# A change to a kernel

A Trainium2 kernel in raw Bass. Each change is traced through the code before it is run; then its result is given, and at the end why.

## The inputs

The reference program's inputs, by name, type and shape:

~~~text
L0_attn_hidden_states: float32 [1, 4096, 256]
L0_attn_position_embeddings: float32 [25, 256]
L0_attn_Wq: float32 [256, 256]
L0_attn_Wk: float32 [256, 256]
L0_attn_Wv: float32 [256, 256]
L0_attn_Wpost: float32 [256, 256]
L0_attn_Wrel: float32 [256, 256]
L0_attn_per_dim_scale: float32 [32]
L0_ffn_norm_weight: float32 [256]
L0_ffn_router_weight: float32 [8, 256]
L0_ffn_gate_up_weight: float32 [8, 1408, 256]
L0_ffn_down_weight: float32 [8, 256, 704]
L0_ffn_residual_alpha: float32 []
~~~

## The kernel

This version passes the check below. Parts that the changes do not touch are left out, as marked.

~~~python
from contextlib import ExitStack
import numpy as np
import concourse.bass as bass
from concourse import mybir
ALU = mybir.AluOpType
ACT = mybir.ActivationFunctionType
F32 = mybir.dt.float32
F32R = mybir.dt.float32r
I32 = mybir.dt.int32
AX_X = mybir.AxisListType.X
P = 128
T, D = 4096, 256
KD = D // P
H, DH = 8, 32
HM = 5
HC = P // DH
CHUNK, PAST = 12, 12
CTX = CHUNK + PAST
NPOS = CTX + 1
SOFTCAP = 50.0
Q_SCALE = DH ** -0.5 / np.log(2.0)
K_SCALE = np.log(1.0 + np.e) / np.log(2.0)
LN_EPS, RMS_EPS = 1e-5, 1e-6
GB = 9
GQ = GB * CHUNK
GK = GQ + PAST
NWIN = 3
NG = -(-(-(-T // CHUNK)) // GB)
LASTT = T - (NG - 1) * GQ
NODD, NEVEN = GB // 2, GB - GB // 2
HK = GK // 2
ORDER = list(range(-1, GB, 2)) + list(range(0, GB, 2))
HV = DH + 1
E, HID = 8, 704
TT = T // P
NB = (2 * T + E * (P - 1)) // P
NB_MIN = 2 * T // P
HALF = HID // 2
HCH = -(-HID // P)
HIDP = HCH * P
GU_COLS = KD * 2 * HID
WC = GU_COLS + HCH * D
NRING = 3
HI, LO = 0, 1
PASSES = ((HI, HI), (HI, LO), (LO, HI))
REST = HID - (HCH - 1) * P
NPC = 4
PC = WC // NPC
NST = 4
NXG = 5
NXW = 7
LPE = 2 * NPC
PCS = 2 * NPC
TB = 8
NSTEP = 5
OOB = 2 * T
ALPHA_LO, ALPHA_HI = -0.5, 2.0
C_ID, C_TRI, C_ONE, C_IOTA = 0, P, 2 * P, 3 * P
C_MASK = 4 * P
C_TOK = C_MASK + GQ
C_OOB = C_TOK + TT
C_BLK = C_OOB + 1
C_EXP = C_BLK + NB
C_IN = C_EXP + E
C_OUT = C_IN + GK
NC = C_OUT + GK
def constants():
    c = np.zeros((P, NC), np.float32)
    p = np.arange(P)
    c[:, C_ID:C_ID + P] = np.eye(P)
    c[:, C_TRI:C_TRI + P] = p[:, None] < p[None, :]
    c[:, C_ONE:C_ONE + P] = 1.0
    c[:, C_IOTA:C_IOTA + P] = p[None, :]
    blk = np.repeat(ORDER, CHUNK)
    before = blk[PAST:][None, :] - blk[:, None]
    c[:GK, C_MASK:C_MASK + GQ] = (before >= 0) & (before <= 1)
# ... lines 77 to 80 left out
    row = (blk + 1) * CHUNK + np.tile(np.arange(CHUNK), GB + 1)
    c[row, C_IN + np.arange(GK)] = 1.0
    c[np.arange(GK), C_OUT + np.roll(row, -PAST)] = 1.0
    return c
def program(nc, x, pos_t, wq, wk, wv, wpost, wrel, dim_scale, norm_w, router_t, w_raw, alpha, const_d,
            xn_d, nrm_d, bd_d, w_split, out):
    with ExitStack() as ctx:
        cursor = [-(-nc.sbuf_base // 32) * 32]
        def sb(name, shape, dt=F32, at=None):
            n = 4 * int(np.prod(shape[1:]))
            if at is None:
                at = cursor[0]
                cursor[0] += -(-n // 32) * 32
            return nc.alloc_sbuf_tensor_at(name, shape, dt, offset=at)
        def sem(name):
            return ctx.enter_context(nc.semaphore(name))
        psum = ctx.enter_context(nc.psum_tensor("psum", [P, 8, 512], F32))
        const = sb("const", [P, NC])
        att_w = sb("att_w", [P, 2, KD, D])
        WQ, WK = range(2)
        vp_w = sb("vp_w", [P, 2, 2, KD, D], F32R)
        WV, WP = range(2)
        rel_bd = sb("rel_bd", [P, KD, HC, NPOS])
        q_scale = sb("q_scale", [P, 8])
        gat_i = sb("gat_i", [P, NB], I32)
        sca_i = sb("sca_i", [P, NB], I32)
        slot_w = sb("slot_w", [P, NB])
        blk_slot = sb("blk_slot", [1, NB], I32)
        blk_load = sb("blk_load", [1, NB], I32)
        first_blk = sb("first_blk", [1, E], I32)
        in_use = sb("in_use", [1, 2], I32)
        xg = sb("xg", [P, NXG, D])
        ident = const[:, C_ID:C_ID + P]
        tri = const[:, C_TRI:C_TRI + P]
        ones = const[:, C_ONE:C_ONE + P]
        iota = const[:, C_IOTA:C_IOTA + P]
        mask = const[0:GK, C_MASK:C_MASK + GQ]
        perm_in = const[0:GK, C_IN:C_IN + GK]
        perm_out = const[0:GK, C_OUT:C_OUT + GK]
        ring_at = cursor[0]
        w_ring = sb("w_ring", [P, NRING, 2, WC], F32R)
        raw_at = cursor[0]
        raw = sb("raw", [P, NST, PC])
        vp_raw = sb("vp_raw", [P, 2, KD, D], at=raw_at)
        xn_all = sb("xn_all", [P, TT, D], at=ring_at)
        x_all = sb("x_all", [P, TT, D], at=ring_at + 2 * 2 * WC * 4)
        spare = sb("spare", [P, 15, D])
        def tile8(i):
            return spare[:, i, :].rearrange("p (t e) -> p t e", e=E)
        sizes = dict(win=(NWIN + 1) * D, xnT=2 * KD * GK, qT=4 * KD * GQ, kT=4 * KD * GK, bd=2 * H * NPOS,
                     shb=2 * H * CTX, rep=H * GK, v1=5 * H * HV, ex=2 * H * GQ, xw=NXW * D, o=D, res=2 * D)
        arena_at = cursor[0]
        arena = sb("arena", [P, sum(sizes.values())])
        at, off = {}, 0
        for name, n in sizes.items():
            at[name] = arena[:, off:off + n]
            off += n
        win = at["win"].rearrange("p (b d) -> p b d", b=NWIN + 1)
        xw = at["xw"].rearrange("p (b d) -> p b d", b=NXW)
        xnT = at["xnT"].rearrange("p (b k n) -> p b k n", b=2, k=KD)
        qT = at["qT"].rearrange("p (b k n) -> p b k n", b=4, k=KD)
        kT = at["kT"].rearrange("p (b k n) -> p b k n", b=4, k=KD)
        v1 = at["v1"].rearrange("p (b h n) -> p b h n", b=5, h=H)
        bd = at["bd"].rearrange("p (b n h) -> p b n h", b=2, h=H)
        spread = at["rep"].rearrange("p (h a r n) -> p h a r n", h=H, a=2, n=CHUNK)
        shifted = at["shb"].rearrange("p (b a n h) -> p b a n h", b=2, h=H, a=2)
        ex = at["ex"].rearrange("p (b h n) -> p b h n", b=2, h=H)
        o_sb = at["o"].rearrange("p (h n) -> p h n", h=H)
        res = at["res"].rearrange("p (b d) -> p b d", b=2)
        xv = sb("xv", [P, 2, KD, GK], F32R)
        oT_hi = sb("oT_hi", [P, KD, GK], F32R)
        oT_lo = sb("oT_lo", [P, KD, GK], F32R)
        xT = sb("xT", [P, 2, 2, KD, P], F32R, at=arena_at)
        hT = sb("hT", [P, 2, 2, HCH, P], F32R, at=arena_at + 4 * 4 * KD * P)
        assert 4 * KD * P + 4 * HCH * P <= sum(list(sizes.values())[:list(sizes).index("rep")])
        sg = spare[:, 0:6, :].rearrange("p t n -> p (t n)")[:, 0:2 * HID].rearrange("p (b n) -> p b n", b=2)
        hb = spare[:, 6:12, :].rearrange("p t n -> p (t n)")[:, 0:2 * HIDP].rearrange("p (b n) -> p b n", b=2)
        y = spare[:, 12:14, :]
        mv = sb("mv", [P, TT, 2])
        st6 = spare[:, 13, 0:TT * 6].rearrange("p (t n) -> p t n", n=6)
        small = sb("small", [P, 8, TT])
        e8 = sb("e8", [P, 8, E])
        e8i = sb("e8i", [P, 3, E], I32)
        sl_i = sb("sl_i", [P, 4, TT], I32)
        al = sb("al", [P, 2])
        be = spare[0:1, 0:3, :].rearrange("p a n -> p (a n)")[:, 0:NB * E].rearrange("p (n e) -> p n e", e=E)
        bef = sb("bef", [1, 4, NB])
        rden = sb("rden", [P, H])
        tab = spare[:, 13, 0:3 * NB].rearrange("p (a n) -> p a n", n=NB)
        rt_w = sb("rt_w", [P, 2, KD, E])
        nwp = sb("nwp", [P, KD])
        s_tok = sb("s_tok", [P, TT])
        wrel_s = xg[:, 0:2, :]
        pos_s = xg[:, 2, 0:KD * NPOS].rearrange("p (k n) -> p k n", k=KD)
        nrmT = spare[:, 8:10, :].rearrange("p a (k n) -> p a k n", k=KD)
        oh = spare[:, 0:8, :].rearrange("p (b a) n -> p b (a n)", b=2).rearrange("p b (t n) -> p b t n", n=P)
        ohb = [t.rearrange("p a n -> p (a n)")[:, 0:TB * 2 * NB].rearrange("p (t a n) -> p t a n", a=2, n=NB)
               for t in (spare[:, 8:13, :], xg)]
        s_const = sem("s_const")
        s_dim = sem("s_dim")
        s_small = sem("s_small")
        s_attw = sem("s_attw")
        s_vpw = sem("s_vpw")
        s_vph = sem("s_vph")
        s_vpl = sem("s_vpl")
        s_xvl = sem("s_xvl")
        s_oth = sem("s_oth")
        s_x = [sem(f"s_x{i}") for i in range(5)]
        s_raw = [sem(f"s_raw{i}") for i in range(NST)]
        s_hi = sem("s_hi")
        s_spl = sem("s_spl")
        s_wst = [sem(f"s_wst{i}") for i in range(PCS)]
        s_w = sem("s_w")
        s_st = sem("s_st")
        s_rt = sem("s_rt")
        s_sq = sem("s_sq")
        s_xn = sem("s_xn")
# ... lines 198 to 212 left out
        s_ini = sem("s_ini")
        s_win = [sem(f"s_win{i}") for i in range(NWIN + 1)]
        s_xr = [sem(f"s_xr{i}") for i in range(NXW)]
        s_xs = sem("s_xs")
# ... lines 217 to 245 left out
        s_out = [sem(f"s_out{i}") for i in range(2)]
        s_g = [sem(f"s_g{i}") for i in range(NXG)]
        s_xt = sem("s_xt")
        s_xte = sem("s_xte")
# ... lines 250 to 261 left out
        TPS = 4
        S_L = 3
        S_R = TT // TPS + 2
        S_HOT = S_R + 5
        S_OH = S_R + 11
        NBAT = 2 * TT // TB
        XCH = TT // 4
        X0 = XCH // 2
        PARTS = [(0, X0), (X0, XCH)] + [(i * XCH, (i + 1) * XCH) for i in range(1, TT // XCH)]
        NRT = 4
        def window(g):
            return g % NWIN if g < NG - 1 else NWIN
        def tokens(g):
            return min((g + 1) * GQ, T) - g * GQ
        def stores(g, b):
            return sum(i % 2 == b for i in range(g + 1))
        def piece(n):
            return E - 1 - n // NPC, slice(n % NPC * PC, (n % NPC + 1) * PC)
        def split_slot(e):
            return e if e < NRING else e % 2
        def split_stores(n):
            return sum(piece(m)[0] >= NRING for m in range(n % PCS, n, PCS))
        NSPL = E * NPC
        CHUNKS = [(0, X0), (X0, XCH), (XCH, TT)]
        S_N = 2
        NPS = 4
        XND = XCH + 6
        def normalised(eng, t):
            if t < XND:
                eng.wait_ge(s_xn, t + 1)
            else:
                eng.wait_ge(s_xnd, t - XND + 1)
        def logit_tiles(s):
            first = TPS * (s - 1) if s < S_L else TPS * (s - 2)
            return range(first, first + TPS) if s >= 1 and s != S_L and first < TT else range(0)
        def pieces(s):
            n = s - 4 if s < 8 else s - 6 if s >= 10 else -1
            return range(n, n + 1) if 0 <= n < NSPL else range(0)
        def x_bank(b):
            return {0: 4, 1: 5}.get(b, 7)
        def tile_rows(dram, i):
            first, last = PARTS[i]
            return dram[first * P:last * P, :].rearrange("(t p) d -> p t d", p=P)
        def near_rows(g):
            t0 = g * GQ - PAST if g else 0
            end, rows = g * GQ + GQ, []
            while t0 < end:
                n = min(end, (t0 // P + 1) * P) - t0
                rows.append((t0 // P, t0 % P, t0 - (g * GQ - PAST), n))
                t0 += n
            return rows
        def windows(g):
            return sum(len(near_rows(i)) if i < NWIN else 1 for i in range(g + 1) if window(i) == window(g))
        def stage(eng, blocks, b, work):
            if 0 <= b < NB_MIN:
                work(b)
            elif NB_MIN <= b < NB:
                with eng.If(blocks > b):
                    work(b)
        block = ctx.enter_context(nc.Block())
        @block.sync
        def _(sp):
            def load_part(i):
                first, last = PARTS[i]
                sp.dma_start(x_all[:, first:last, :], tile_rows(x, i)).then_inc(s_x[i], 16)
            load_part(0)
            for i in range(HC):
                sp.dma_start(q_scale[DH * i:DH * (i + 1), 1:2], dim_scale).then_inc(s_dim, 16)
            sp.dma_start(const[:, :], const_d).then_inc(s_const, 16)
            load_part(1)
            for i, w in enumerate((wq, wk)):
# ... lines 333 to 341 left out
            sp.wait_ge(s_ini, 5)
            for g in range(NWIN):
                for tile, first, row, n in near_rows(g):
                    sp.wait_ge(s_xn, tile + 1)
                    sp.dma_start(win[row:row + n, window(g), :], xn_all[first:first + n, tile, :]).then_inc(
                        s_win[window(g)], 16)
            def rows_stored(done, g):
                for i, (first, last) in enumerate(PARTS):
                    if max(g * GQ - PAST, 0) < last * P and (g + 1) * GQ > first * P:
                        sp.wait_ge(done[i], 16)
            def load_window(g):
                b = window(g)
                if b < NWIN:
                    sp.wait_ge(s_t, g - NWIN + 1)
                    sp.wait_ge(s_xs, g - NWIN + 1)
                rows_stored(s_xnst, g)
                sp.dma_start(win[0:PAST + tokens(g), b, :],
                             xn_d[g * GQ - PAST:g * GQ + tokens(g), :]).then_inc(s_win[b], 16)
            def load_x(g):
                if g >= NXW:
                    sp.wait_ge(s_r2, g - NXW + 1)
                sp.dma_start(xw[PAST:PAST + tokens(g), g % NXW, :], x[g * GQ:g * GQ + tokens(g), :]).then_inc(
                    s_xr[g % NXW], 16)
            def flat_out(g):
                sp.wait_ge(s_bde, g + 1)
                sp.dma_start(bd_d[g], bd[0:GQ, g % 2, :, :].rearrange("q n h -> q (n h)")).then_inc(s_bdw[g % 2], 16)
            def shift_in(g):
                b = g % 2
                sp.wait_ge(s_bdw[b], 16 * (g // 2 + 1))
                if g >= 2:
                    sp.wait_ge(s_rep, g - 1)
                src = bd_d[g].rearrange("(n c) f -> n (c f)", c=CHUNK)[:, 0:CHUNK * CTX * H].rearrange(
                    "n (c f) -> n c f", c=CHUNK)
                r, half = NODD * CHUNK, PAST * H
                dst = shifted[:, b, :, :, :].rearrange("q a n h -> q (a n h)")
                sp.dma_start(dst[0:r, 0:half], src[0:NODD, :, half:2 * half]).then_inc(s_band[b], 16)
                sp.dma_start(dst[0:r, half:2 * half], src[0:NODD, :, 0:half]).then_inc(s_band[b], 16)
                sp.dma_start(dst[r:GQ, :], src[NODD:GB]).then_inc(s_band[b], 16)
            def load_expert(e, i):
                sp.wait_ge(s_w, 1 + 16 * ((e - NRING) * LPE + i))
                half, cols = i // NPC, slice(i % NPC * PC, (i % NPC + 1) * PC)
                sp.dma_start(w_ring[:, e % NRING, half, cols].bitcast(F32), w_split[e, :, half, cols]).then_inc(s_w, 16)
            load_x(0)
            load_x(1)
            for s in range(NG + NSTEP):
                if s < NG:
                    flat_out(s)
                if NWIN <= s + 3 < NG:
                    load_window(s + 3)
                if s + 2 < NG:
# ... lines 392 to 411 left out
        def _(pool):
            def normed(t):
                normalised(pool, t)
                pool.tensor_scalar(x_all[:, t, :], xn_all[:, t, :], s_tok[:, t:t + 1], None, ALU.mult).then_inc(s_nrm, 1)
            def add_x(g):
                pool.wait_ge(s_xr[g % NXW], 16 * (g // NXW + 1))
                pool.wait_ge(s_win[window(g)], 16 * windows(g))
                pool.tensor_tensor(xw[0:GK, g % NXW, :], xw[0:GK, g % NXW, :], win[0:GK, window(g), :],
                                   ALU.add).then_inc(s_xs, 1)
            def split(n):
                e, cols = piece(n)
                hi, lo = w_ring[:, split_slot(e), HI, cols], w_ring[:, split_slot(e), LO, cols]
                pool.wait_ge(s_hi, n + 1)
                pool.tensor_tensor(lo, raw[:, n % NST, :], hi.bitcast(F32), ALU.subtract).then_inc(s_spl, 1)
                if e >= NRING:
                    pool.wait_ge(s_spl, n + 1)
                    pool.dma_start(w_split[e, :, :, cols], w_ring[:, split_slot(e), :, cols].bitcast(F32)).then_inc(
                        s_wst[n % PCS], 16)
            def gather(b):
                if b >= NXG:
                    pool.wait_ge(s_xt, b - NXG + 1)
                pool.indirect_dma_start(
                    out=xg[:, b % NXG, :], out_offset=None, in_=nrm_d,
                    in_offset=bass.IndirectOffsetOnAxis(ap=gat_i[:, b:b + 1], axis=0),
                    bounds_check=T - 1, oob_is_err=False).then_inc(s_g[b % NXG], 16)
            pool.memset(win[:, 0, :], 0.0).then_inc(s_ini, 1)
            pool.memset(win[:, NWIN, :], 0.0).then_inc(s_ini, 1)
            pool.memset(v1[:, :, :, DH:HV], 1.0).then_inc(s_ini, 1)
            pool.memset(o_sb[:, :, :], 0.0).then_inc(s_ini, 1)
            pool.memset(xw[:, :, :], 0.0).then_inc(s_ini, 1)
            pool.wait_ge(s_vph, 1)
# ... lines 443 to 465 left out
            def scatter(b):
                pool.wait_ge(s_y, b + 1)
                pool.wait_ge(s_sc, 16 * b)
                pool.indirect_dma_start(
                    out=out, out_offset=bass.IndirectOffsetOnAxis(ap=sca_i[:, b:b + 1], axis=0),
                    in_=y[:, b % 2, :], in_offset=None, bounds_check=T - 1, oob_is_err=False,
                    compute_op=ALU.add).then_inc(s_sc, 16)
            for b in range(4, NXG):
                gather(b)
            blocks = pool.value_load(in_use[0:1, 0:1], min_val=NB_MIN, max_val=NB)
            for i in range(2):
                pool.wait_ge(s_out[i], 16 * stores(NG - 1, i))
            for b in range(NB):
                stage(pool, blocks, b + NXG, gather)
                stage(pool, blocks, b, scatter)
            total = pool.value_load(in_use[0:1, 1:2], min_val=16 * NB_MIN, max_val=16 * NB)
            pool.wait_ge(s_sc, total)
        @block.scalar
        def _(act):
# ... lines 485 to 491 left out
            def deviation(i):
                first, last = CHUNKS[i]
                act.wait_ge(s_st, i + 1)
                act.activation(small[:, 0, first:last], small[:, 1, first:last], ACT.Sqrt).then_inc(s_sq, 1)
                act.wait_ge(s_nb, i + 1)
            def normalise(first, last):
                for t in range(first, last):
                    act.activation(xn_all[:, t, :], x_all[:, t, :], ACT.Identity, bias=small[:, 6, t:t + 1],
                                   scale=small[:, 2, t:t + 1]).then_inc(s_xn, 1)
            def store_xn(i):
                first, last = PARTS[i]
                normalised(act, min(last, XND) - 1)
                normalised(act, last - 1)
                act.dma_start(tile_rows(xn_d, i), xn_all[:, first:last, :]).then_inc(s_xnst[i], 16)
            def store_normed(i):
                act.wait_ge(s_nrm, (i + 1) * NRT)
                act.dma_start(nrm_d[i * NRT * P:(i + 1) * NRT * P, :].rearrange("(t p) d -> p t d", p=P),
                              x_all[:, i * NRT:(i + 1) * NRT, :]).then_inc(s_nrmst, 16)
            def load_raw(n):
                if n < NSPL:
                    e, cols = piece(n)
                    if n == 0:
                        act.wait_ge(s_vpl, 1)
                    if n >= NST:
                        act.wait_ge(s_spl, n - NST + 1)
                    act.dma_start(raw[:, n % NST, :], w_raw[e, :, cols]).then_inc(s_raw[n % NST], 16)
            def normed_evac(t):
                act.wait_ge(s_nt, t + 1)
                if t >= 2:
                    act.wait_ge(s_lg, t - 1)
                act.activation(nrmT[:, t % 2, :, :], psum[:, 4, D:2 * D].rearrange("p (k n) -> p k n", k=KD),
                               ACT.Copy).then_inc(s_nte, 1)
# ... lines 524 to 542 left out
            def round_x(b):
                act.wait_ge(s_xt, b + 1)
                if b >= 2:
                    act.wait_ge(s_up, b - 1)
                loaded = act.value_load(blk_load[0:1, b:b + 1], min_val=1, max_val=1 + 16 * LPE * (E - NRING))
                act.wait_ge(s_w, loaded)
                for k in range(KD):
                    ins = act.activation(xT[:, b % 2, HI, k, :], psum[:, x_bank(b), k * P:(k + 1) * P], ACT.Copy,
                                         scale=nwp[:, k:k + 1])
                ins.then_inc(s_xte, 1)
            def evac_x(g):
                act.wait_ge(s_t, g + 1)
                if g:
                    act.wait_ge(s_v, g)
                turned = psum[:, 2, 0:KD * GK].rearrange("p (k n) -> p k n", k=KD)
                act.activation(xv[:, HI, :, :], turned, ACT.Copy)
                act.activation(xnT[:, g % 2, :, :], turned, ACT.Copy).then_inc(s_te, 1)
            def repeat(g):
                act.wait_ge(s_band[g % 2], 48 * (g // 2 + 1))
                if g:
                    act.wait_ge(s_s, g)
                for a in range(2):
                    rel = shifted[0:GQ, g % 2, a, :, :].rearrange("p (r n) h -> p h r n", r=1)
                    ins = act.activation(spread[0:GQ, :, a, :, :],
                                         rel.to_broadcast([GQ, H, HK // CHUNK, CHUNK]), ACT.Copy)
                ins.then_inc(s_rep, 1)
            act.wait_ge(s_qs, 3)
            evac_x(0)
            for s in range(NG + NSTEP):
# ... lines 572 to 584 left out
                if 0 <= s - 3 < NG:
                    g = s - 3
                    act.wait_ge(s_s, g + 1)
                    sc = psum[0:GK, 0:HC, 0:KD * GQ]
                    act.activation(sc, sc, ACT.Tanh, scale=1.0 / SOFTCAP).then_inc(s_th, 1)
                    act.wait_ge(s_th, g + 1)
                    if g >= 2:
                        act.wait_ge(s_pv, g - 1)
                    act.activation(ex[0:GK, g % 2, :, :].rearrange("p (i h) n -> p i (h n)", i=HC), sc, ACT.Exp,
                                   scale=SOFTCAP).then_inc(s_ex, 1)
                if lt:
# ... lines 596 to 631 left out
            def silu(b):
                act.wait_ge(s_gt, b + 1)
                if b >= 2:
                    act.wait_ge(s_h, b - 1)
                act.activation(sg[:, b % 2, :].rearrange("p (a n) -> p a n", a=2), psum[:, 0:2, 0:HALF],
                               ACT.Silu).then_inc(s_sg, 1)
            def round_h(b):
                act.wait_ge(s_ht, b + 1)
                if b >= 2:
                    act.wait_ge(s_dn, b - 1)
                act.activation(hT[:, b % 2, HI, :, :].rearrange("p (a k) n -> p a (k n)", a=2),
                               psum[:, 4:6, 0:3 * P], ACT.Copy).then_inc(s_hta, 1)
            blocks = act.value_load(in_use[0:1, 0:1], min_val=NB_MIN, max_val=NB)
            for b in range(NB + 1):
                stage(act, blocks, b, silu)
                stage(act, blocks, b + 1, round_x)
                stage(act, blocks, b - 1, round_h)
        @block.vector
        def _(dve):
            chain = [0]
            def link(ins):
                chain[0] += 1
                ins.then_inc(s_rt, 1)
                dve.wait_ge(s_rt, chain[0])
            def row(i, shape):
                return small[:, i, :].rearrange("p (t a) -> p t a", a=1).to_broadcast(shape)
            S8 = [P, TT, E]
            link(dve.memset(rel_bd[:, :, :, :], 0.0))
            dve.wait_ge(s_dim, 16 * HC)
            link(dve.tensor_scalar(q_scale[:, 6:7], q_scale[:, 1:2], -1.0, None, ALU.mult))
            dve.tensor_tensor(q_scale[:, 2:3], q_scale[:, 1:2], q_scale[:, 6:7], ALU.max).then_inc(s_qs, 1)
            dve.wait_ge(s_ea, 1)
            dve.tensor_scalar(q_scale[:, 4:5], q_scale[:, 3:4], 1.0, None, ALU.add).then_inc(s_qs, 1)
            dve.wait_ge(s_ea, 2)
            dve.wait_ge(s_qs, 2)
            link(dve.tensor_scalar(q_scale[:, 6:7], q_scale[:, 4:5], -1.0, None, ALU.add))
            link(dve.tensor_scalar(q_scale[:, 7:8], q_scale[:, 6:7], 0.0, None, ALU.is_equal))
            link(dve.tensor_tensor(q_scale[:, 6:7], q_scale[:, 6:7], q_scale[:, 7:8], ALU.add))
            link(dve.reciprocal(q_scale[:, 6:7], q_scale[:, 6:7]))
            link(dve.scalar_tensor_tensor(out=q_scale[:, 6:7], in0=q_scale[:, 5:6], scalar=q_scale[:, 6:7],
                                          in1=q_scale[:, 7:8], op0=ALU.mult, op1=ALU.add))
            link(dve.tensor_tensor(q_scale[:, 6:7], q_scale[:, 6:7], q_scale[:, 3:4], ALU.mult))
            link(dve.scalar_tensor_tensor(out=q_scale[:, 6:7], in0=q_scale[:, 1:2], scalar=0.0,
                                          in1=q_scale[:, 6:7], op0=ALU.max, op1=ALU.add))
            dve.tensor_scalar(q_scale[:, 0:1], q_scale[:, 6:7], float(Q_SCALE), None, ALU.mult).then_inc(s_qs, 1)
            mean, var = mv[:, :, 0], mv[:, :, 1]
            def tile_stats(first, last):
                for t in range(first, last):
                    for n, part in enumerate(PARTS):
                        if t == part[0]:
                            dve.wait_ge(s_x[n], 16)
                    ins = dve.bn_stats(st6[:, t, :], x_all[:, t, :])
                link(ins)
                for t in range(first, last):
                    ins = dve.bn_aggr(mv[:, t, :], st6[:, t, :])
                link(ins)
            def spread_of(i):
                c = slice(*CHUNKS[i])
                dve.tensor_scalar(small[:, 1, c], var[:, c], LN_EPS, None, ALU.add).then_inc(s_st, 1)
                dve.wait_ge(s_sq, i + 1)
                link(dve.reciprocal(small[:, 2, c], small[:, 0, c]))
                dve.scalar_tensor_tensor(out=small[:, 6, c], in0=mean[:, c], scalar=-1.0, in1=small[:, 2, c],
                                         op0=ALU.mult, op1=ALU.mult).then_inc(s_nb, 1)
            def token_scale():
                link(dve.tensor_tensor(small[:, 5, :], small[:, 2, :], small[:, 2, :], ALU.mult))
                link(dve.tensor_tensor(small[:, 5, :], small[:, 5, :], var, ALU.mult))
                dve.tensor_scalar(small[:, 4, :], small[:, 5, :], RMS_EPS, None, ALU.add).then_inc(s_st, 1)
                dve.wait_ge(s_sq, len(CHUNKS) + 1)
                dve.reciprocal(s_tok[:, :], small[:, 3, :]).then_inc(s_stok, 1)
# ... lines 701 to 703 left out
            def layernorm(t):
                dve.tensor_scalar(xn_all[:, t, :], x_all[:, t, :], mean[:, t:t + 1], small[:, 2, t:t + 1],
                                  ALU.subtract, ALU.mult).then_inc(s_xnd, 1)
            dve.wait_ge(s_small, 16 * 4)
# ... lines 708 to 710 left out
            for k in range(KD):
                dve.wait_ge(s_rel, 1)
                for i in range(HC):
                    dve.tensor_copy(rel_bd[DH * i:DH * (i + 1), k, i, :],
                                    psum[DH * i:DH * (i + 1), 3, k * NPOS:(k + 1) * NPOS]).then_inc(s_qs, 1)
            def routing():
# ... lines 717 to 726 left out
                link(dve.tensor_tensor(tile8(3), tile8(2), row(1, S8), ALU.mult))
                eidx = const[:, C_EXP:C_EXP + E].rearrange("p (a e) -> p a e", a=1).to_broadcast(S8)
                def best(prob, row_of):
                    link(dve.tensor_reduce(small[:, row_of, :], prob, AX_X, ALU.max))
                def first_of(prob, row_of):
                    link(dve.tensor_tensor(tile8(8), prob, row(row_of, S8), ALU.is_equal))
                    link(dve.scalar_tensor_tensor(out=tile8(9), in0=tile8(8), scalar=-float(E), in1=eidx,
                                                  op0=ALU.mult, op1=ALU.add))
                def hot_of(hot):
                    link(dve.tensor_reduce(small[:, 7, :], tile8(9), AX_X, ALU.min))
                    link(dve.tensor_scalar(small[:, 7, :], small[:, 7, :], float(E), None, ALU.add))
                    link(dve.tensor_tensor(hot, eidx, row(7, S8), ALU.is_equal))
# ... lines 739 to 791 left out
                link(dve.tensor_tensor(be[:, :, :],
                                       const[0:1, C_BLK:C_BLK + NB].rearrange("p (n a) -> p n a", a=1).to_broadcast(
                                           [1, NB, E]),
                                       e8[0:1, 1, :].rearrange("p (a e) -> p a e", a=1).to_broadcast([1, NB, E]),
# ... lines 796 to 803 left out
                dve.tensor_tensor(blk_slot[:, :], bef[:, 0, :], bef[:, 2, :], ALU.add).then_inc(s_w, 1)
                blk = const[:, C_BLK:C_BLK + NB].rearrange("p (a n) -> p a n", a=1).to_broadcast([P, TB, NB])
                pos = iota.rearrange("p (a n) -> p a n", a=1).to_broadcast([P, TB, P])
                def per(a, n):
                    return a.rearrange("p (t a) -> p t a", a=1).to_broadcast([P, TB, n])
                for j in range(NBAT):
                    yield
# ... lines 811 to 817 left out
                    dve.tensor_tensor(ohb[j % 2][:, :, 0, :], ohb[j % 2][:, :, 0, :],
                                      per(const[:, C_TOK + t:C_TOK + t + TB], NB), ALU.mult).then_inc(s_oh, 1)
                yield
                dve.wait_ge(s_inv, 2 * TT)
# ... lines 822 to 824 left out
                dve.tensor_copy(gat_i[:, :], tab[:, 1, :]).then_inc(s_tab, 1)
                link(dve.tensor_scalar(tab[:, 2, :], tab[:, 0, :], 0.0, const[:, C_OOB:C_OOB + 1], ALU.is_equal,
                                       ALU.mult))
                link(dve.tensor_tensor(tab[:, 2, :], tab[:, 2, :], tab[:, 0, :], ALU.add))
                dve.tensor_scalar(sca_i[:, :], tab[:, 2, :], -1.0, None, ALU.add).then_inc(s_tab, 1)
                yield
            def hidden(b):
                dve.wait_ge(s_up, b + 1)
                dve.wait_ge(s_sg, b + 1)
                if b >= 2:
                    dve.wait_ge(s_ht, b - 1)
                dve.tensor_tensor(hb[:, b % 2, 0:HID].rearrange("p (a n) -> p a n", a=2), psum[:, 2:4, 0:HALF],
                                  sg[:, b % 2, :].rearrange("p (a n) -> p a n", a=2), ALU.mult)
                dve.tensor_tensor(hb[:, b % 2, HID:HIDP], psum[:, 3, HALF - REST:HALF], sg[:, b % 2, HID - REST:HID],
                                  ALU.mult).then_inc(s_h, 1)
            def rest_x(b):
                dve.wait_ge(s_xte, b + 1)
                for k in range(KD):
                    ins = dve.scalar_tensor_tensor(out=xT[:, b % 2, LO, k, :], in0=psum[:, x_bank(b), k * P:(k + 1) * P],
                                                   scalar=nwp[:, k:k + 1], in1=xT[:, b % 2, HI, k, :].bitcast(F32),
                                                   op0=ALU.mult, op1=ALU.subtract)
                ins.then_inc(s_xtl, 1)
            route = routing()
            def rest_v(g):
                dve.wait_ge(s_te, g + 1)
                dve.tensor_tensor(xv[:, LO, :, :], psum[:, 2, 0:KD * GK].rearrange("p (k n) -> p k n", k=KD),
                                  xv[:, HI, :, :].bitcast(F32), ALU.subtract).then_inc(s_xvl, 1)
            rest_v(0)
            for s in range(NG + NSTEP):
# ... lines 854 to 862 left out
                if 0 <= s - 4 < NG:
# ... lines 864 to 868 left out
                    if g:
                        dve.wait_ge(s_ot, g)
                    dve.tensor_tensor(o_sb[0:GQ, :, :], pv[:, :, 0:DH],
                                      rden[0:GQ, :].rearrange("p (h n) -> p h n", n=1).to_broadcast([GQ, H, DH]),
                                      ALU.mult).then_inc(s_o, 1)
# ... lines 874 to 920 left out
            def rest_h(b):
                dve.wait_ge(s_hta, b + 1)
                dve.tensor_tensor(hT[:, b % 2, LO, :, :].rearrange("p (a k) n -> p a (k n)", a=2), psum[:, 4:6, 0:3 * P],
                                  hT[:, b % 2, HI, :, :].bitcast(F32).rearrange("p (a k) n -> p a (k n)", a=2),
                                  ALU.subtract).then_inc(s_htl, 1)
                dve.wait_ge(s_htl, b + 1)
                dve.tensor_copy(hT[REST:P, b % 2, HI, HCH - 1, :],
                                hT[REST:P, b % 2, LO, HCH - 1, :].bitcast(F32)).then_inc(s_htb, 1)
            def weigh(b):
                dve.wait_ge(s_dn, b + 1)
                if b >= 2:
                    dve.wait_ge(s_sc, 16 * (b - 1))
                dve.tensor_scalar(y[:, b % 2, :], psum[:, 6, 0:D], slot_w[:, b:b + 1], None, ALU.mult).then_inc(s_y, 1)
            blocks = dve.value_load(in_use[0:1, 0:1], min_val=NB_MIN, max_val=NB)
            for b in range(1, NB + 2):
                stage(dve, blocks, b, hidden)
                stage(dve, blocks, b + 1, rest_x)
                stage(dve, blocks, b - 1, rest_h)
                stage(dve, blocks, b - 2, weigh)
        @block.tensor
        def _(pe):
            def mm(out_ap, lhs, rhs, first, last):
                return pe.matmul(out_ap, lhs, rhs, start=first, stop=last)
            def logits(t):
                if t >= 1:
                    u = t - 1
                    pe.wait_ge(s_nte, u + 1)
                    if u == 0:
                        pe.wait_ge(s_rtw, 1)
                    for k in range(KD):
                        ins = mm(psum[:, 4, u * E:(u + 1) * E], nrmT[:, u % 2, k, :], rt_w[:, 1, k, :], k == 0, k == KD - 1)
                    ins.then_inc(s_lg, 1)
                if t < TT:
                    normalised(pe, t)
                    for k in range(KD):
                        ins = pe.transpose(psum[:, 4, D + k * P:D + (k + 1) * P], xn_all[:, t, k * P:(k + 1) * P], ident)
                    ins.then_inc(s_nt, 1)
            def count():
                pe.wait_ge(s_cnt, 1)
                hot = spare[:, 12, :]
                mm(psum[:, 4, 0:TT * E], tri, hot, True, True).then_inc(s_cnt, 1)
                mm(psum[:, 4, TT * E:2 * TT * E], ones, hot, True, True).then_inc(s_cnt, 1)
            def tables(j):
                if 0 <= j < NBAT:
                    pe.wait_ge(s_oh, j + 1)
                    for n in range(TB):
                        mm(psum[:, 4, 0:2 * NB], oh[:, j % 2, n, :], ohb[j % 2][:, n, :, :].rearrange("p a n -> p (a n)"),
                           j == 0 and n == 0, j == NBAT - 1 and n == TB - 1).then_inc(s_inv, 1)
            def turn(g):
                pe.wait_ge(s_win[window(g)], 16 * windows(g))
                if g:
                    pe.wait_ge(s_te, g)
                    pe.wait_ge(s_xvl, g)
                if g >= 4:
                    pe.wait_ge(s_ex, g - 3)
                for k in range(KD):
                    ins = pe.matmul(psum[:, 2, k * GK:(k + 1) * GK], win[0:GK, window(g), k * P:(k + 1) * P], perm_in,
                                    start=True, stop=True, is_transpose=True)
                ins.then_inc(s_t, 1)
            def turn_x(b):
                pe.wait_ge(s_g[b % NXG], 16 * (b // NXG + 1))
                if b:
                    pe.wait_ge(s_xtl, b)
                if b == 1:
                    pe.wait_ge(s_bde, NG)
                    pe.wait_ge(s_ve, NG)
                if b == 2:
                    pe.wait_ge(s_r2, NG)
                for k in range(KD):
                    ins = pe.transpose(psum[:, x_bank(b), k * P:(k + 1) * P], xg[:, b % NXG, k * P:(k + 1) * P], ident)
                ins.then_inc(s_xt, 1)
            slots = [None] * NB
            def gate_up(b):
                slots[b] = pe.value_load(blk_slot[0:1, b:b + 1], min_val=0, max_val=NRING - 1)
                pe.wait_ge(s_xtl, b + 1)
                for j in (0, 1, 2, 3) if b else (2, 3, 0, 1):
                    if b and j == 0:
                        pe.wait_ge(s_sg, b)
                    if b and j == 2:
                        pe.wait_ge(s_h, b)
                    if not b and j == 2:
                        pe.wait_ge(s_ex, NG)
                    for k in range(KD):
                        for px, pw in PASSES:
                            first = (k * 2 * HID) + j * HALF
                            w = w_ring[:, bass.ds(slots[b], 1), pw, first:first + HALF].rearrange("p s n -> p (s n)")
                            ins = mm(psum[:, j, 0:HALF], xT[:, b % 2, px, k, :], w,
                                     k == 0 and (px, pw) == PASSES[0], k == KD - 1 and (px, pw) == PASSES[-1])
                    if b and j == 1:
                        ins.then_inc(s_gt, 1)
                    if not b and j == 3:
                        ins.then_inc(s_up, 1)
                ins.then_inc(s_up if b else s_gt, 1)
            def turn_h(b):
                pe.wait_ge(s_h, b + 1)
                if b:
                    pe.wait_ge(s_hta, b)
                    pe.wait_ge(s_htb, b)
                for c in range(HCH):
                    ins = pe.transpose(psum[:, 4 + c // 3, (c % 3) * P:(c % 3 + 1) * P], hb[:, b % 2, c * P:(c + 1) * P],
                                       ident)
                ins.then_inc(s_ht, 1)
            def down(b):
                pe.wait_ge(s_hta, b + 1)
                pe.wait_ge(s_htb, b + 1)
                if b:
                    pe.wait_ge(s_y, b)
                slot = slots[b] if b < NB_MIN else pe.value_load(blk_slot[0:1, b:b + 1], min_val=0, max_val=NRING - 1)
                for c in range(HCH):
                    for ph, pw in PASSES if c < HCH - 1 else PASSES[:2]:
                        first = GU_COLS + c * D
                        w = w_ring[:, bass.ds(slot, 1), pw, first:first + D].rearrange("p s n -> p (s n)")
                        ins = mm(psum[:, 6, 0:D], hT[:, b % 2, ph, c, :], w,
                                 c == 0 and (ph, pw) == PASSES[0], c == HCH - 1 and (ph, pw) == PASSES[1])
                ins.then_inc(s_dn, 1)
            def values(g):
                pe.wait_ge(s_mkd, g + 1)
                pe.wait_ge(s_ve, g + 1)
                if g:
                    pe.wait_ge(s_ote, g)
                for h in (*range(HM, H), *range(HM)):
                    if h == 0:
                        pe.wait_ge(s_mk, g + 1)
                    head = HC * (h % KD) + h // KD
                    ins = mm(psum[0:GQ, 6, head * HV:(head + 1) * HV], ex[0:GK, g % 2, h, :], v1[0:GK, g % 5, head, :],
                             True, True)
                ins.then_inc(s_pv, 1)
            def project(g):
                pe.wait_ge(s_ote, g + 1)
                if g:
                    pe.wait_ge(s_r2, g)
                for k in range(KD):
                    for po, pw in PASSES:
                        ins = mm(psum[0:GK, 7, 0:D], (oT_hi, oT_lo)[po][:, k, :], vp_w[:, pw, WP, k, :],
                                 k == 0 and (po, pw) == PASSES[0], k == KD - 1 and (po, pw) == PASSES[-1])
                ins.then_inc(s_po, 1)
            def scores(g):
                pe.wait_ge(s_rep, g + 1)
                if g:
                    pe.wait_ge(s_ex, g)
                for i in (0, 3, 2, 1):
                    if i == 0:
                        pe.wait_ge(s_qe, min(g + 3, NG))
                    if i == 2:
                        pe.wait_ge(s_te, min(g + 4, NG))
                        pe.wait_ge(s_xvl, min(g + 4, NG))
                    if i == 1:
                        pe.wait_ge(s_ke, min(g + 3, NG))
                    for k in range(KD):
                        pe.matmul(psum[0:GK, i, k * GQ:(k + 1) * GQ],
                                  spread[0:GQ, HC * k + i, :, :, :].rearrange("p a r n -> p (a r n)"),
                                  ident[0:GQ, 0:GQ], start=k == 0, stop=False, is_transpose=True)
                for k in range(KD):
                    for i in range(HC):
                        r = slice(DH * i, DH * (i + 1))
                        ins = mm(psum[0:GK, i, k * GQ:(k + 1) * GQ], kT[r, g % 4, k, :], qT[r, g % 4, k, :], False, k == KD - 1)
                ins.then_inc(s_s, 1)
            def turn_out(g):
                pe.wait_ge(s_o, g + 1)
                for k in range(KD):
                    ins = pe.matmul(psum[:, 6, k * GK:(k + 1) * GK],
                                    o_sb[0:GK, HC * k:HC * (k + 1), :].rearrange("p h n -> p (h n)"), perm_out,
                                    start=True, stop=True, is_transpose=True)
                ins.then_inc(s_ot, 1)
            def queries_keys(s):
                src = xnT[:, s % 2, :, :]
                pe.wait_ge(s_te, s + 1)
                if s:
                    pe.wait_ge(s_qe, s)
                    pe.wait_ge(s_ke, s)
                if s >= 3:
                    pe.wait_ge(s_ex, s - 2)
                for m in range(KD):
                    for k in range(KD):
                        ins = mm(psum[:, 0, m * GQ:(m + 1) * GQ], att_w[:, WQ, k, m * P:(m + 1) * P],
                                 src[:, k, PAST:GK], k == 0, k == KD - 1)
                ins.then_inc(s_q, 1)
                for m in range(KD):
                    for k in range(KD):
                        ins = mm(psum[:, 1, m * GK:(m + 1) * GK], att_w[:, WK, k, m * P:(m + 1) * P],
                                 src[:, k, :], k == 0, k == KD - 1)
                ins.then_inc(s_k, 1)
            def rows_v(s):
                if s:
                    pe.wait_ge(s_bde, s)
                    pe.wait_ge(s_ve, s)
                pe.wait_ge(s_xvl, s + 1)
                for k in range(KD):
                    for px, pw in PASSES:
                        ins = mm(psum[0:GK, 5, 0:D], xv[:, px, k, :], vp_w[:, pw, WV, k, :],
                                 k == 0 and (px, pw) == PASSES[0], k == KD - 1 and (px, pw) == PASSES[-1])
                ins.then_inc(s_v, 1)
            def biases(s):
                pe.wait_ge(s_qe, s + 1)
                pe.wait_ge(s_ve, s + 1)
                for k in range(KD):
                    ins = mm(psum[0:GQ, 5, D + k * HC * NPOS:D + (k + 1) * HC * NPOS], qT[:, s % 4, k, :],
                             rel_bd[:, k, :, :].rearrange("p h n -> p (h n)"), True, True)
                ins.then_inc(s_bd, 1)
            pe.wait_ge(s_const, 16)
            turn(0)
            pe.wait_ge(s_rb, 32)
            for m in range(KD):
                for k in range(KD):
                    ins = mm(psum[:, 3, m * NPOS:(m + 1) * NPOS], wrel_s[:, k, m * P:(m + 1) * P], pos_s[:, k, :],
                             k == 0, k == KD - 1)
            ins.then_inc(s_rel, 1)
            pe.wait_ge(s_attw, 32)
            pe.wait_ge(s_qs, 3)
            pe.wait_ge(s_vpl, 1)
            for s in range(NG + NSTEP):
                if s == NG + 3:
                    pe.wait_ge(s_spl, NSPL - 1)
                    gate_up(0)
                if s == S_HOT:
                    count()
                tables(s - S_OH - 1)
                if 0 <= s - 3 < NG:
# ... lines 1139 to 1144 left out
                if 0 <= s - 4 < NG:
                    values(s - 4)
                if s < NG:
                    rows_v(s)
# ... lines 1149 to 1162 left out
                if s == 0:
                    pe.wait_ge(s_qs, 3 + KD * HC)
                if s < NG:
                    biases(s)
# ... lines 1167 to 1179 left out
def weights(gate_up, down):
    w = np.zeros((E, P, WC), gate_up.dtype)
    w[:, :, :GU_COLS] = gate_up.reshape(E, 2 * HID, KD, P).transpose(0, 3, 2, 1).reshape(E, P, GU_COLS)
    dn = np.concatenate([down, down[:, :, HID - REST:]], axis=2)
    w[:, :, GU_COLS:] = dn.reshape(E, D, HCH, P).transpose(0, 3, 2, 1).reshape(E, P, HCH * D)
    return w
def kernel(**inputs):
    import concourse.bacc as _bacc
    from concourse.bass_utils import run_bass_kernel_spmd as _run
    def arr(name):
        return np.asarray(inputs[name])
    def turned(a, *axes):
        return np.ascontiguousarray(np.transpose(a, axes))
    arrays = {
        "x": np.ascontiguousarray(arr("L0_attn_hidden_states").reshape(T, D)),
# ... lines 1195 to 1204 left out
        "alpha": np.ascontiguousarray(arr("L0_ffn_residual_alpha").reshape(1, 1)),
        "const": constants(),
    }
    nc = _bacc.Bacc("TRN2", target_bir_lowering=False, num_devices=1)
    args = [nc.dram_tensor("in_" + n, a.shape, mybir.dt.from_np(a.dtype), kind="ExternalInput").ap() for n, a in arrays.items()]
    args.append(nc.dram_tensor("xn_d", (T, D), F32, kind="Internal").ap())
    args.append(nc.dram_tensor("nrm_d", (T, D), F32, kind="Internal").ap())
    args.append(nc.dram_tensor("bd_d", (NG, GQ, NPOS * H), F32, kind="Internal").ap())
    args.append(nc.dram_tensor("w_split", (E, P, 2, WC), F32, kind="Internal").ap())
    args.append(nc.dram_tensor("out", (T, D), F32, kind="ExternalOutput").ap())
    program(nc, *args)
    r = _run(nc, [{"in_" + n: a for n, a in arrays.items()}], core_ids=[0])
    return r.results[0]["out"].reshape(1, T, D)
~~~

## The check

Each version is built for the chip and then run in the instruction-level simulator with its race detector on. The run must end, and the outputs must be finite and agree with the reference within bounds. A version can fail by a data race, a semaphore race, a deadlock, NaN or inf, wrong values, a read of memory that it has not written, or a refusal by the build. The simulator fills memory that was never written with NaN and refuses most reads of bytes that still belong to an earlier tile.

## Change 1, to the kernel above

~~~diff
--- before.py
+++ after.py
@@ -95,6 +95,7 @@
         def sem(name):
             return ctx.enter_context(nc.semaphore(name))
         psum = ctx.enter_context(nc.psum_tensor("psum", [P, 8, 512], F32))
+        const_at = cursor[0]
         const = sb("const", [P, NC])
         att_w = sb("att_w", [P, 2, KD, D])
         WQ, WK = range(2)
@@ -109,21 +110,27 @@
         blk_load = sb("blk_load", [1, NB], I32)
         first_blk = sb("first_blk", [1, E], I32)
         in_use = sb("in_use", [1, 2], I32)
+        xg_at = cursor[0]
         xg = sb("xg", [P, NXG, D])
         ident = const[:, C_ID:C_ID + P]
         tri = const[:, C_TRI:C_TRI + P]
         ones = const[:, C_ONE:C_ONE + P]
         iota = const[:, C_IOTA:C_IOTA + P]
         mask = const[0:GK, C_MASK:C_MASK + GQ]
-        perm_in = const[0:GK, C_IN:C_IN + GK]
-        perm_out = const[0:GK, C_OUT:C_OUT + GK]
+        const_m = sb("const_m", [P, NC], F32R, at=const_at)
+        xg_m = sb("xg_m", [P, NXG, D], F32R, at=xg_at)
+        ident_m = const_m[:, C_ID:C_ID + P]
+        perm_in = const_m[0:GK, C_IN:C_IN + GK]
+        perm_out = const_m[0:GK, C_OUT:C_OUT + GK]
         ring_at = cursor[0]
         w_ring = sb("w_ring", [P, NRING, 2, WC], F32R)
         raw_at = cursor[0]
         raw = sb("raw", [P, NST, PC])
         vp_raw = sb("vp_raw", [P, 2, KD, D], at=raw_at)
         xn_all = sb("xn_all", [P, TT, D], at=ring_at)
+        xn_m = sb("xn_m", [P, TT, D], F32R, at=ring_at)
         x_all = sb("x_all", [P, TT, D], at=ring_at + 2 * 2 * WC * 4)
+        spare_at = cursor[0]
         spare = sb("spare", [P, 15, D])
         def tile8(i):
             return spare[:, i, :].rearrange("p (t e) -> p t e", e=E)
@@ -131,11 +138,16 @@
                      shb=2 * H * CTX, rep=H * GK, v1=5 * H * HV, ex=2 * H * GQ, xw=NXW * D, o=D, res=2 * D)
         arena_at = cursor[0]
         arena = sb("arena", [P, sum(sizes.values())])
-        at, off = {}, 0
+        arena_m = sb("arena_m", [P, sum(sizes.values())], F32R, at=arena_at)
+        at, at_m, off = {}, {}, 0
         for name, n in sizes.items():
             at[name] = arena[:, off:off + n]
+            at_m[name] = arena_m[:, off:off + n]
             off += n
         win = at["win"].rearrange("p (b d) -> p b d", b=NWIN + 1)
+        win_m = at_m["win"].rearrange("p (b d) -> p b d", b=NWIN + 1)
+        o_m = at_m["o"].rearrange("p (h n) -> p h n", h=H)
+        spread_m = at_m["rep"].rearrange("p (h a r n) -> p h a r n", h=H, a=2, n=CHUNK)
         xw = at["xw"].rearrange("p (b d) -> p b d", b=NXW)
         xnT = at["xnT"].rearrange("p (b k n) -> p b k n", b=2, k=KD)
         qT = at["qT"].rearrange("p (b k n) -> p b k n", b=4, k=KD)
@@ -155,6 +167,7 @@
         assert 4 * KD * P + 4 * HCH * P <= sum(list(sizes.values())[:list(sizes).index("rep")])
         sg = spare[:, 0:6, :].rearrange("p t n -> p (t n)")[:, 0:2 * HID].rearrange("p (b n) -> p b n", b=2)
         hb = spare[:, 6:12, :].rearrange("p t n -> p (t n)")[:, 0:2 * HIDP].rearrange("p (b n) -> p b n", b=2)
+        hb_m = sb("hb_m", [P, 2, HIDP], F32R, at=spare_at + 6 * D * 4)
         y = spare[:, 12:14, :]
         mv = sb("mv", [P, TT, 2])
         st6 = spare[:, 13, 0:TT * 6].rearrange("p (t n) -> p t n", n=6)
@@ -941,6 +954,8 @@
         def _(pe):
             def mm(out_ap, lhs, rhs, first, last):
                 return pe.matmul(out_ap, lhs, rhs, start=first, stop=last)
+            def moved(out_ap):
+                return out_ap.bitcast(F32R)
             def logits(t):
                 if t >= 1:
                     u = t - 1
@@ -953,7 +968,7 @@
                 if t < TT:
                     normalised(pe, t)
                     for k in range(KD):
-                        ins = pe.transpose(psum[:, 4, D + k * P:D + (k + 1) * P], xn_all[:, t, k * P:(k + 1) * P], ident)
+                        ins = pe.transpose(moved(psum[:, 4, D + k * P:D + (k + 1) * P]), xn_m[:, t, k * P:(k + 1) * P], ident_m)
                     ins.then_inc(s_nt, 1)
             def count():
                 pe.wait_ge(s_cnt, 1)
@@ -974,7 +989,7 @@
                 if g >= 4:
                     pe.wait_ge(s_ex, g - 3)
                 for k in range(KD):
-                    ins = pe.matmul(psum[:, 2, k * GK:(k + 1) * GK], win[0:GK, window(g), k * P:(k + 1) * P], perm_in,
+                    ins = pe.matmul(moved(psum[:, 2, k * GK:(k + 1) * GK]), win_m[0:GK, window(g), k * P:(k + 1) * P], perm_in,
                                     start=True, stop=True, is_transpose=True)
                 ins.then_inc(s_t, 1)
             def turn_x(b):
@@ -987,7 +1002,8 @@
                 if b == 2:
                     pe.wait_ge(s_r2, NG)
                 for k in range(KD):
-                    ins = pe.transpose(psum[:, x_bank(b), k * P:(k + 1) * P], xg[:, b % NXG, k * P:(k + 1) * P], ident)
+                    ins = pe.transpose(moved(psum[:, x_bank(b), k * P:(k + 1) * P]), xg_m[:, b % NXG, k * P:(k + 1) * P],
+                                       ident_m)
                 ins.then_inc(s_xt, 1)
             slots = [None] * NB
             def gate_up(b):
@@ -1017,8 +1033,8 @@
                     pe.wait_ge(s_hta, b)
                     pe.wait_ge(s_htb, b)
                 for c in range(HCH):
-                    ins = pe.transpose(psum[:, 4 + c // 3, (c % 3) * P:(c % 3 + 1) * P], hb[:, b % 2, c * P:(c + 1) * P],
-                                       ident)
+                    ins = pe.transpose(moved(psum[:, 4 + c // 3, (c % 3) * P:(c % 3 + 1) * P]),
+                                       hb_m[:, b % 2, c * P:(c + 1) * P], ident_m)
                 ins.then_inc(s_ht, 1)
             def down(b):
                 pe.wait_ge(s_hta, b + 1)
@@ -1067,9 +1083,9 @@
                     if i == 1:
                         pe.wait_ge(s_ke, min(g + 3, NG))
                     for k in range(KD):
-                        pe.matmul(psum[0:GK, i, k * GQ:(k + 1) * GQ],
-                                  spread[0:GQ, HC * k + i, :, :, :].rearrange("p a r n -> p (a r n)"),
-                                  ident[0:GQ, 0:GQ], start=k == 0, stop=False, is_transpose=True)
+                        pe.matmul(moved(psum[0:GK, i, k * GQ:(k + 1) * GQ]),
+                                  spread_m[0:GQ, HC * k + i, :, :, :].rearrange("p a r n -> p (a r n)"),
+                                  ident_m[0:GQ, 0:GQ], start=k == 0, stop=False, is_transpose=True)
                 for k in range(KD):
                     for i in range(HC):
                         r = slice(DH * i, DH * (i + 1))
@@ -1078,8 +1094,8 @@
             def turn_out(g):
                 pe.wait_ge(s_o, g + 1)
                 for k in range(KD):
-                    ins = pe.matmul(psum[:, 6, k * GK:(k + 1) * GK],
-                                    o_sb[0:GK, HC * k:HC * (k + 1), :].rearrange("p h n -> p (h n)"), perm_out,
+                    ins = pe.matmul(moved(psum[:, 6, k * GK:(k + 1) * GK]),
+                                    o_m[0:GK, HC * k:HC * (k + 1), :].rearrange("p h n -> p (h n)"), perm_out,
                                     start=True, stop=True, is_transpose=True)
                 ins.then_inc(s_ot, 1)
             def queries_keys(s):
~~~

### Trace

1. The diff, in order.
- `const_at`, `xg_at` and `spare_at` record the cursor before `const`, `xg` and `spare`.
- `const_m`, `xg_m`, `xn_m`, `arena_m` are F32R tensors at the addresses of `const`, `xg`, `xn_all`, `arena`. `perm_in` and `perm_out` now come from `const_m`, and `ident_m` is new.
- `at_m` gives `win_m`, `o_m`, `spread_m`. `hb_m` sits at `spare_at + 6 * D * 4`.
- `moved(out_ap)` bitcasts a PSUM output to F32R.
- Six transpose sites change operands and output view: `logits` (bank 4), `turn` (bank 2), `turn_x` (banks 4, 5, 7), `turn_h` (banks 4 and 5), `scores` (banks 0 to 3), `turn_out` (bank 6).
- No semaphore, wait, increment, loop bound or start/stop flag changes.

2. Addresses. `cursor` begins at a multiple of 32 and grows by multiples of 32, so a recorded cursor equals the offset the next `sb` takes. `const_at` is directly before `const`, `xg_at` directly before `xg` and `spare_at` directly before `spare`. Calls to `sb` with `at=` leave the cursor alone. `xn_m` uses `ring_at`, as `xn_all` does, with the same shape. `arena_m` takes `arena_at` and the same sum. SBUF growth is zero bytes.

3. Is `hb_m` on the bytes of `hb`? HCH = ceil(704/128) = 6 and HIDP = 768. `hb` is `spare[:, 6:12, :]`, flattened to 6*256 = 1536 elements and cut to 2*768 = 1536. It starts 6*256*4 = 6144 bytes into `spare`, which is exactly the `hb_m` offset. Buffer 1 starts 768 elements later in both. The views agree.

4. Shapes of the other views. `rep` has H*GK = 8*120 = 960 = 8*2*5*12, since HK = 60 and n = 12. `spread_m` therefore matches `spread` index for index. `o` has 256 = 8*32. `win` has 4*256. The loop fills `at` and `at_m` with one `off`, so the slices coincide.

5. Who writes the bytes read under the new names?
- `const_m`: `sp.dma_start(const[:, :], const_d)`, and PE waits `pe.wait_ge(s_const, 16)` before `turn(0)`.
- `win_m`: memsets plus window DMAs. For g=0, `near_rows(0)` is one piece of rows 0 to 107 placed at row 12, and the memset of `win[:, 0, :]` supplies rows 0 to 11. `sp.wait_ge(s_ini, 5)` orders that memset before the DMA, and `turn(0)` waits 16*windows(0) = 16. For g=1, t0=96 gives 96..127 and 128..215, two DMAs, so the wait is 32. At the last g, window 3 is used: tokens = 4096 - 37*108 = 100, so 112 rows are loaded, and `pool.memset(win[:, NWIN, :], 0.0)` fills the other eight.
- `xn_m`: `normalised(pe, t)` waits on the writer of tile t.
- `xg_m`: `s_g[b % NXG]` at 16*(b//5+1): 16 for b=0, 32 for b=5.
- `hb_m`: `pe.wait_ge(s_h, b + 1)`, raised by the second of two DVE writes to `hb`. Both are on DVE's strict FIFO queue, as before.
- `spread_m`: `s_rep`. `o_m`: `s_o`, with rows 108 to 119 zeroed by the `o_sb` memset.

No view reads bytes without a writer, provided written state follows addresses. The kernel already overlays `xT` on the arena and `xn_all` on the ring, so address-based allocation is in use.

6. Write-after-read through the new names. Can DVE overwrite `o_sb` while `turn_out` reads `o_m`? `if g: dve.wait_ge(s_ot, g)` stands before the write. `spread` is rewritten after `act.wait_ge(s_s, g)`, and `s_s` is raised by the last matmul behind the transposes; matmuls complete in program order. `hb` is guarded by `dve.wait_ge(s_ht, b - 1)` at depth two. A reused `xg` slot waits `s_xt`. Every increment at these sites remains on the last transpose of its group, or in `scores` on the last matmul.

7. Is F32R legal as an operand? TensorE reads SBUF, and `xv`, `xT`, `hT`, `vp_w`, `w_ring` are already F32R matmul operands. Each changed call has both inputs F32R and the output F32R, which suits the Trainium skill's PSUM page: a transpose writes the input dtype uncast. Free sizes 120, 128 and 108 are even, and bank use is at most 384 fp32.

8. Could the build demand that F32R operands be produced by an instruction that rounds? The writers of `const`, `win`, `xn_all`, `hb`, `o_sb` and `spread` store F32. In the passing code `load_expert` writes `w_ring[...].bitcast(F32)` by DMA, and those bytes feed F32R matmuls, so plain fp32 stores into F32R operands occur there, though `w_ring` also has F32R writers. The new names are separate tensors with no F32 writer of their own. The printed lines show no refusal, but this remains an uncertain point.

9. Does F32R lose mantissa bits? An ordinary F32R product would, which is why PASSES has HI and LO parts. These calls are all transposes: `pe.transpose` or `is_transpose=True`, with a 0/1 identity or permutation. The Trainium skill's uncast wording favours moving all 32 bits. If they were rounded instead, `rest_v` would yield near-zero LO parts and router logits would shift. The Trainium skill does not name F32R for exactness.

10. Accumulation in `scores`. For bank i, k=0 transposes with start=True into columns 0..107, clearing the bank's bits and setting its columns. k=1 with start=False finds columns 108..215 clear and overwrites. Then the F32 matmuls `mm(..., False, k == KD - 1)` add onto both. This needs the transpose to set the bits. The PSUM page excepts 1- and 2-byte outputs only; F32R is four bytes, and the fp32 transpose is measured to set them. The output rows are 0..119 in both.

11. Bank 4 in `logits`. A transpose with start=True clears bits for the whole bank. Each logit pair for u completes before the transpose of t, so no open group is cut. `tables` and `count` are unchanged. ScalarE and DVE read the results through F32 views of the same words.

12. Left-out parts (rest of constants, kernel, round_piece, routing) are not judged. `ident`, `spread` and the F32 views still exist for any unseen use. `perm_in` and `perm_out` have changed dtype, and their printed uses all have F32R partners.

13. Weighing. Synchronisation and addresses are intact. Residual risks are a producer check by the build and rounding in an F32R transpose. The riskiest access is the `scores` transpose into banks 0 to 3 followed by accumulation; its `is_transpose=True` with four-byte matching dtypes closes it. A pass is forecast.

Verdict before the run: it passes the check (chance of passing: 77 in 100).

### Result

The version read memory that it had not written, or went out of bounds.

~~~text
RuntimeError: Attempt to read data for sbuf tensor const_m_62 (id: 19) accessed memory that's potentially conflicting with
  - const_49 (line 94, 
~~~

## Why change 1 failed

Another version passed the same check. Against the failing version:

~~~diff
--- before.py
+++ after.py
@@ -95,7 +95,6 @@
         def sem(name):
             return ctx.enter_context(nc.semaphore(name))
         psum = ctx.enter_context(nc.psum_tensor("psum", [P, 8, 512], F32))
-        const_at = cursor[0]
         const = sb("const", [P, NC])
         att_w = sb("att_w", [P, 2, KD, D])
         WQ, WK = range(2)
@@ -117,11 +116,11 @@
         ones = const[:, C_ONE:C_ONE + P]
         iota = const[:, C_IOTA:C_IOTA + P]
         mask = const[0:GK, C_MASK:C_MASK + GQ]
-        const_m = sb("const_m", [P, NC], F32R, at=const_at)
+        turns = sb("turns", [P, P + 2 * GK], F32R)
         xg_m = sb("xg_m", [P, NXG, D], F32R, at=xg_at)
-        ident_m = const_m[:, C_ID:C_ID + P]
-        perm_in = const_m[0:GK, C_IN:C_IN + GK]
-        perm_out = const_m[0:GK, C_OUT:C_OUT + GK]
+        ident_m = turns[:, 0:P]
+        perm_in = turns[0:GK, P:P + GK]
+        perm_out = turns[0:GK, P + GK:P + 2 * GK]
         ring_at = cursor[0]
         w_ring = sb("w_ring", [P, NRING, 2, WC], F32R)
         raw_at = cursor[0]
@@ -190,6 +189,7 @@
         ohb = [t.rearrange("p a n -> p (a n)")[:, 0:TB * 2 * NB].rearrange("p (t a n) -> p t a n", a=2, n=NB)
                for t in (spare[:, 8:13, :], xg)]
         s_const = sem("s_const")
+        s_turns = sem("s_turns")
         s_dim = sem("s_dim")
         s_small = sem("s_small")
         s_attw = sem("s_attw")
@@ -670,6 +670,9 @@
                 return small[:, i, :].rearrange("p (t a) -> p t a", a=1).to_broadcast(shape)
             S8 = [P, TT, E]
             link(dve.memset(rel_bd[:, :, :, :], 0.0))
+            dve.wait_ge(s_const, 16)
+            dve.tensor_copy(ident_m, ident).then_inc(s_turns, 1)
+            dve.tensor_copy(turns[:, P:P + 2 * GK], const[:, C_IN:C_IN + 2 * GK]).then_inc(s_turns, 1)
             dve.wait_ge(s_dim, 16 * HC)
             link(dve.tensor_scalar(q_scale[:, 6:7], q_scale[:, 1:2], -1.0, None, ALU.mult))
             dve.tensor_tensor(q_scale[:, 2:3], q_scale[:, 1:2], q_scale[:, 6:7], ALU.max).then_inc(s_qs, 1)
@@ -1134,6 +1137,7 @@
                              rel_bd[:, k, :, :].rearrange("p h n -> p (h n)"), True, True)
                 ins.then_inc(s_bd, 1)
             pe.wait_ge(s_const, 16)
+            pe.wait_ge(s_turns, 2)
             turn(0)
             pe.wait_ge(s_rb, 32)
             for m in range(KD):
~~~

The message reports a read made as `const_m` of memory it treats as potentially conflicting with `const`. In the failing version `const_m = sb("const_m", [P, NC], F32R, at=const_at)` covers exactly the bytes of `const`. Only `sp.dma_start(const[:, :], const_d)` is printed as filling them, and no line writes under the name `const_m`. `ident_m`, `perm_in` and `perm_out` are all cut from it. The first such read in PE order is `perm_in` in `turn(0)`, the likely site, as the message names no instruction.

The rule comes from the message: data written as one SBUF tensor may be refused when read as another at the same address. It is not a complete rule. The passing version still reads `xg_m`, `xn_m`, `arena_m` views and `hb_m` over F32 owners, and nothing printed explains why those are accepted.

The repair drops `const_at` and `const_m`, gives `turns` its own space, fills it with two `dve.tensor_copy` calls after `s_const` reaches 16, and holds PE with `pe.wait_ge(s_turns, 2)`. That satisfies the check and cures no wrong read of bytes. In the failing version the DMA fills all of `const`, and PE waits for the full 16, which the Trainium skill's DMA page says means the data has landed. A chip would read the intended bytes (not run).

The trace in hindsight. Step 5 went wrong. It listed the writer of `const_m` as `sp.dma_start(const[:, :], const_d)`, a write under another name, and then accepted it "provided written state follows addresses". That proviso was never tested. Its support, the overlays `xT` and `xn_all`, does not bear on it: `xT` is filled under its own name by `round_x` and `rest_x`, and `xn_all` by `normalise` and `layernorm`, before their reads. They show that space can be shared, not that one name may read what another wrote.

The passing code changed dtype with `.bitcast(F32)` on the same tensor. The diff instead made a second tensor with no writer, which the printed lines show. Step 8 even noted the new names had "no F32 writer of their own", but used it only about rounding, and step 13 left the aliasing out of its risks.

Step 7's "at most 384 fp32" holds only as the number of columns a group of transposes writes in one bank (`turn_h`); as an extent it does not, since `logits` writes `psum[:, 4, D + k * P:D + (k + 1) * P]`, up to column 512, exactly the bank's end.

To carry over. When a change reads bytes through a second SBUF tensor allocated at the same address only to alter the dtype, look for a write under that tensor's own name before its first read. Treat its absence as a risk of refusal by the checker, even where data and waits are right.
